# A change to a kernel

A Trainium2 kernel in raw Bass. Each change is traced through the code before it is run; then its result is given, and at the end why.

## The inputs

The reference program's inputs, by name, type and shape:

~~~text
x: float32 [8, 512, 256]
ctx_768: float32 [8, 1024, 192]
L0_xattn_w_q: float32 [256, 1024]
L0_xattn_w_kv: float32 [192, 2048]
L0_xattn_w_out: float32 [1024, 256]
L0_xattn_b_out: float32 [256]
L0_ffn_Wr: float32 [256, 8]
L0_ffn_br: float32 [8]
L0_ffn_W1: float32 [8, 256, 256]
L0_ffn_b1: float32 [8, 256]
L0_ffn_W2: float32 [8, 256, 256]
L0_ffn_b2: float32 [8, 256]
L1_xattn_q_w: float32 [256, 256]
L1_xattn_q_b: float32 [256]
L1_xattn_k_w: float32 [256, 192]
L1_xattn_k_b: float32 [256]
L1_xattn_v_w: float32 [256, 192]
L1_xattn_v_b: float32 [256]
L1_xattn_o_w: float32 [256, 256]
L1_xattn_o_b: float32 [256]
L1_ffn_W_in: float32 [256, 1024]
L1_ffn_b_in: float32 [1024]
L1_ffn_W_out: float32 [1024, 256]
L1_ffn_b_out: float32 [256]
~~~

## The kernel

This version passes the check below. Parts that the changes do not touch are left out, as marked.

~~~python
from contextlib import ExitStack
import concourse.bass as bass
from concourse import mybir
F32 = mybir.dt.float32
F32R = mybir.dt.float32r
I32 = mybir.dt.int32
U32 = mybir.dt.uint32
ALU = mybir.AluOpType
ACT = mybir.ActivationFunctionType
AX = mybir.AxisListType
P = 128
B, NQ, D = 8, 512, 256
NK, DC = 1024, 192
DC1 = DC - P
QT = NQ // P
KT = NK // P
DCH = D // P
EPS = 1e-5
# ... lines 19 to 25 stand in the diff
NG, GH = 4, 4
QD = 32
JQ = D // HD1
SCALE1 = HD1 ** -0.5
FF = 1024
FFT = FF // P
MAGIC = 12582912.0
TINY = 1e-8
GBLK = B * QT
class Pair:
    def __init__(self, b, p, half, parity):
        self.g = b * NP + p
        self.p = p
        self.set = parity
        self.loads = b * (NP // 2) + half + 1
def pair(b, p):
    return Pair(b, p, p // 2, p % 2)
def pair_in_loop(b, h, u):
    return Pair(b, 2 * h + 1 + u, h + (u + 1) // 2, (1 + u) % 2)
def normalise_rows(nc, dve, xb, stats, mv, veps, rstd, xn, s_ln, s_rstd, b, count):
    for qt in range(QT):
        nc.vector.bn_stats(stats[:, qt, :], xb[qt]).then_inc(s_ln, 1)
    dve.wait_ge(s_ln, 14 * b + 4)
    nc.vector.memset(veps[:], 0.0).then_inc(s_ln, 1)
    for qt in range(QT):
        nc.vector.bn_aggr(mv[:, qt, :], stats[:, qt, :]).then_inc(s_ln, 1)
    dve.wait_ge(s_ln, 14 * b + 9)
    nc.vector.tensor_scalar(veps[:], mv[:, :, 1], EPS, None, ALU.add).then_inc(s_ln, 1)
    dve.wait_ge(s_rstd, count)
    for qt in range(QT):
        nc.vector.tensor_scalar(xn[:, qt, :], xb[qt], mv[:, qt, 0:1], rstd[:, qt:qt + 1],
                                ALU.subtract, ALU.mult).then_inc(s_ln, 1)
def first_attention(nc, x_sb, ident, ones, mhalf, d):
    with ExitStack() as ctx:
        def sb(name, shape, dt=F32):
            return ctx.enter_context(nc.sbuf_tensor("a0_" + name, shape, dt))
        def psum(name, shape):
            return ctx.enter_context(nc.psum_tensor("a0_" + name, shape, F32))
        def sem(name):
            return ctx.enter_context(nc.semaphore("a0_" + name))
        ctxT = sb("ctxT", [P, 2, NK])
        wv = sb("wv", [P, 2, H0 * HD0])
        wq = sb("wq", [P, 2, DCH, P])
        wk = sb("wk", [P, 2, 2, P])
        wout = sb("wout", [P, NP, D])
        bout = sb("bout", [P, D])
        stats = sb("stats", [P, QT, 6])
        mv = sb("mv", [P, QT, 2])
        veps = sb("veps", [P, QT])
        rstd = sb("rstd", [P, QT])
        xn = sb("xn", [P, QT, D])
        xnT = sb("xnT", [P, DCH, NQ])
        v_all = sb("v_all", [P, KT, H0 * HD0])
        v_pair = sb("v_pair", [P, 2, KT, P])
        k_hh = sb("k_hh", [P, 2, 2, NK], F32R)
        k_lm = sb("k_lm", [P, 2, 2, NK], F32R)
# ... lines 82 to 91 stand in the diff
        ps_o = psum("o", [P, NQ])
        ps_x = psum("x", [P, NQ])
        s_const = sem("const")
        s_ctx = sem("ctx_loaded")
        s_w = [sem("w_loaded0"), sem("w_loaded1")]
        s_vp = [sem("v_pair0"), sem("v_pair1")]
        s_ln = sem("ln_steps")
        s_rstd = sem("rstd")
        s_bias = sem("bias_added")
        s_tr = sem("transposed")
        s_xnT = sem("xnT_ready")
        s_vps = sem("v_projected")
        s_va = sem("v_kept_by_act")
        s_vd = sem("v_kept_by_dve")
        s_kq = sem("kq_projected")
        s_hi = sem("kq_split_hi")
# ... lines 108 to 113 stand in the diff
        s_exp = sem("exp_done")
        s_pv = sem("pv_done")
        s_acc = sem("sums_added")
        s_sel = sem("selectors")
        s_oraw = sem("o_raw_kept")
        s_den = sem("den_done")
        s_rec = sem("recip_done")
        s_ot = sem("oT_ready")
        s_out = sem("out_projected")
        s_x = sem("x_updated")
        block = ctx.enter_context(nc.Block())
        @block.sync
        def _(sp):
            sp.dma_start(ident[:], d["ident"]).then_inc(s_const, 16)
            for b in range(B):
                sp.dma_start(x_sb[:, b * QT:(b + 1) * QT, :],
                             d["x"].rearrange("(t p) f -> p t f", p=P)[:, b * QT:(b + 1) * QT, :]
                             ).then_inc(s_const, 16)
            sp.dma_start(wv[:, 0, :], d["wv"][0:P, :]).then_inc(s_const, 16)
            sp.dma_start(wv[0:DC1, 1, :], d["wv"][P:DC, :]).then_inc(s_const, 16)
            sp.dma_start(wout[:], d["wout"].rearrange("(h p) f -> p h f", p=P)).then_inc(s_const, 16)
            sp.dma_start(bout[:], d["bout"]).then_inc(s_const, 16)
            def load_w(pr, col):
                u = pr.set
                sp.dma_start(wq[:, u], d["wq"][bass.ds(col, 1)].rearrange("a (c k) n -> k (a c) n", k=P)
                             ).then_inc(s_w[u], 16)
                sp.dma_start(wk[:, u, 0, :], d["wk"][bass.ds(col, 1), 0:P, :].rearrange("a k n -> k (a n)")
                             ).then_inc(s_w[u], 16)
                sp.dma_start(wk[0:DC1, u, 1, :],
                             d["wk"][bass.ds(col, 1), P:DC, :].rearrange("a k n -> k (a n)")
                             ).then_inc(s_w[u], 16)
# ... lines 145 to 161 stand in the diff
                load_next(pair(b, 1))
# ... lines 163 to 171 stand in the diff
                    keys = slice(n * 512, (n + 1) * 512)
# ... lines 173 to 196 stand in the diff
                                   ident[:], start=True, stop=True)
                mm.then_inc(s_mrow, 1)
# ... lines 199 to 207 stand in the diff
            def probs_v(pr, t):
                pe.wait_ge(s_exp, KT * pr.g + t + 1)
                for hd in range(2):
                    mm = pe.matmul(ps_o[hd * HD0:(hd + 1) * HD0, :],
                                   v_pair[:, pr.set, t, hd * HD0:(hd + 1) * HD0], prob[:, t % RING, hd, :],
# ... lines 213 to 305 stand in the diff
                u = nx.set
                act.wait_ge(s_kq, 3 * nx.g + 2)
                for hd in range(2):
                    rows = slice(hd * HD0, (hd + 1) * HD0)
                    nc.scalar.copy(k_hh[rows, u, hd, :], ps_m[rows, :, :].rearrange("p a n -> p (a n)")).then_inc(s_hi, 1)
# ... lines 311 to 357 stand in the diff
                    dve.wait_ge(s_hi, 8 * nx.g + 1 + hd)
                    rows = slice(hd * HD0, (hd + 1) * HD0)
                    nc.vector.tensor_tensor(k_lm[0:HD0, u, hd, :],
                                            ps_m[rows, :, :].rearrange("p a n -> p (a n)"),
                                            k_hh[rows, u, hd, :], ALU.subtract).then_inc(s_lo, 1)
                for hd in range(2):
                    dve.wait_ge(s_hi, 8 * nx.g + 3 + hd)
# ... lines 365 to 379 stand in the diff
                nc.vector.tensor_tensor(oT[:, pr.p, :] if isinstance(pr.p, int) else
                                        oT[:, bass.ds(pr.p, 1), :].rearrange("p a n -> p (a n)"),
                                        o_raw[:], recip[:], ALU.mult).then_inc(s_ot, 1)
# ... lines 383 to 452 stand in the diff
            return ctx.enter_context(nc.sbuf_tensor("e_" + name, shape, dt))
        def psum(name, shape):
            return ctx.enter_context(nc.psum_tensor("e_" + name, shape, F32))
        def sem(name):
            return ctx.enter_context(nc.semaphore("e_" + name))
        x8 = sb("x8", [B, D])
        st8 = sb("st8", [B, 6])
        mv8 = sb("mv8", [B, 2])
        ve8 = sb("ve8", [B, 1])
        rs8 = sb("rs8", [B, 1])
        xn8 = sb("xn8", [B, D])
        x8T = sb("x8T", [P, DCH, B])
        wr = sb("wr", [P, DCH, NE])
        br = sb("br", [B, NE])
        logits = sb("logits", [B, NE])
        top = sb("top", [B, 8])
        chosen = sb("chosen", [B, 8], U32)
        chosen_row = sb("chosen_row", [1, B * 8], U32)
        stats = sb("stats", [P, QT, 6])
        mv = sb("mv", [P, QT, 2])
        veps = sb("veps", [P, QT])
        rstd = sb("rstd", [P, QT])
        xn = sb("xn", [P, QT, D])
        xnT = sb("xnT", [P, DCH, B * NQ])
        w1 = sb("w1", [P, 2, 2, DCH, D])
# ... lines 478 to 482 left out
        ps_tr = psum("tr", [P, DCH, NQ])
        ps_h = psum("h", [P, 2, NQ])
        ps_y = psum("y", [P, QT, 512])
        s_const = sem("const")
# ... lines 487 to 491 left out
        s_ln = sem("ln_steps")
        s_rstd = sem("rstd")
        s_tr = sem("transposed")
        s_xnT = sem("xnT_ready")
# ... lines 496 to 500 left out
        s_x = sem("x_updated")
        block = ctx.enter_context(nc.Block())
        @block.sync
        def _(sp):
            sp.dma_start(wr[:], d["wr"].rearrange("(c k) n -> k c n", k=P)).then_inc(s_const, 16)
            sp.dma_start(br[:], d["br"]).then_inc(s_const, 16)
            sp.dma_start(x8[:], x_sb[0:1, 0:GBLK:QT, :]).then_inc(s_x8, 16)
# ... lines 508 to 510 left out
            with sp.Fori(0, B // 2) as i:
                for u in range(2):
                    sp.wait_ge(s_x, QT * (2 * i + u - 2) + 2 * QT)
                    for k in range(2):
                        e = sp.value_load(chosen_row[0:1, bass.ds((2 * i + u) * 8 + k, 1)],
                                          min_val=0, max_val=NE - 1)
                        one = bass.ds(e, 1)
# ... lines 518 to 526 left out
        def _(pe):
            pe.wait_ge(s_rt, 4)
            for c in range(DCH):
                mm = pe.transpose(ps_y[:, 0, c * B:(c + 1) * B], xn8[:, c * P:(c + 1) * P], ident[0:B, 0:B])
            mm.then_inc(s_re, 1)
            pe.wait_ge(s_rt, 5)
            pe.wait_ge(s_const, 32)
            for c in range(DCH):
                mm = pe.matmul(ps_y[0:B, 1, 0:NE], x8T[:, c, :], wr[:, c, :], start=(c == 0), stop=(c == DCH - 1))
            mm.then_inc(s_re, 1)
            with pe.Fori(0, B) as b:
                pe.wait_ge(s_ln, 14 * (b + 1))
                pe.wait_ge(s_xnT, b)
                for c in range(DCH):
                    for qt in range(QT):
                        mm = pe.transpose(ps_tr[:, c, qt * P:(qt + 1) * P], xn[:, qt, c * P:(c + 1) * P], ident[:])
                mm.then_inc(s_tr, 1)
            pe.wait_ge(s_rt, 8)
            with pe.Fori(0, B // 2) as i:
                for u in range(2):
                    b = 2 * i + u
                    pe.wait_ge(s_xnT, b + 1)
                    pe.wait_ge(s_w[u], 128 * (i + 1))
                    for k in range(2):
                        for ft in range(FT):
                            n = 2 * k + ft
                            pe.wait_ge(s_g, 4 * b + n - 1 if n > 0 else 4 * b)
                            for c in range(DCH):
# ... lines 555 to 559 left out
                    pe.wait_ge(s_x, QT * b)
# ... lines 561 to 566 left out
        def _(act):
            with act.Fori(0, B) as b:
                act.wait_ge(s_tr, b + 1)
                nc.scalar.copy(xnT[:, :, bass.ds(b * NQ, NQ)], ps_tr[:]).then_inc(s_xnT, 1)
# ... lines 571 to 581 left out
        def _(dve):
# ... lines 583 to 587 left out
            nc.vector.tensor_scalar(ve8[:], mv8[:, 1:2], EPS, None, ALU.add).then_inc(s_rt, 1)
# ... lines 589 to 594 left out
            dve.wait_ge(s_const, 32)
            nc.vector.tensor_tensor(logits[:], ps_y[0:B, 1, 0:NE], br[:], ALU.add).then_inc(s_rt, 1)
# ... lines 597 to 600 left out
            with dve.Fori(0, B) as b:
                xb = [x_sb[:, bass.ds(b * QT + qt, 1), :].rearrange("p a f -> p (a f)") for qt in range(QT)]
                dve.wait_ge(s_tr, b)
                normalise_rows(nc, dve, xb, stats, mv, veps, rstd, xn, s_ln, s_rstd, b, b + 1)
            with dve.Fori(0, B) as b:
                for qt in range(QT):
# ... lines 607 to 610 left out
                    nc.vector.scalar_tensor_tensor(xq, ps_y[:, qt, 0:D], 0.5, xq, ALU.mult, ALU.add
                                                   ).then_inc(s_x, 1)
        @block.gpsimd
        def _(pool):
            pool.wait_ge(s_rt, 3)
            nc.gpsimd.tensor_tensor(rs8[:], ve8[:], mhalf[0:B, 0:1], ALU.pow).then_inc(s_rp, 1)
            with pool.Fori(0, B) as b:
                pool.wait_ge(s_ln, 14 * b + 10)
                nc.gpsimd.tensor_tensor(rstd[:], veps[:], mhalf[:, 0:QT], ALU.pow).then_inc(s_rstd, 1)
            with pool.Fori(0, B // 2) as i:
                for u in range(2):
# ... lines 622 to 630 left out
                    xb = x_sb[:, bass.ds(b * QT, QT), :]
                    nc.gpsimd.tensor_tensor(xb, xb, bias[:].unsqueeze(1).to_broadcast([P, QT, D]),
                                            ALU.subtract).then_inc(s_bt, 1)
def second_attention(nc, x_sb, ident, mhalf, d, x_dram):
    with ExitStack() as ctx:
        def sb(name, shape, dt=F32):
            return ctx.enter_context(nc.sbuf_tensor("a1_" + name, shape, dt))
        def psum(name, shape):
            return ctx.enter_context(nc.psum_tensor("a1_" + name, shape, F32))
        def sem(name):
            return ctx.enter_context(nc.semaphore("a1_" + name))
        RB = 3
        ctxT = sb("ctxT", [P, 2, NK])
        wqp = sb("wqp", [P, DCH, NG, P])
        wvp = sb("wvp", [P, 2, NG, P])
        wv = sb("wv", [P, 2, D])
# ... lines 647 to 651 left out
        stats = sb("stats", [P, QT, 6])
        mv = sb("mv", [P, QT, 2])
        veps = sb("veps", [P, QT])
        rstd = sb("rstd", [P, QT])
        xn = sb("xn", [P, QT, D])
        xnT = sb("xnT", [P, DCH, NQ])
        v_all = sb("v_all", [P, KT, H1, QD])
# ... lines 659 to 664 left out
        prob = sb("prob", [P, RB, GH, NQ])
# ... lines 666 to 668 left out
        oT = sb("oT", [P, DCH, NQ])
        mhalfs = sb("mhalves", [P, 2, QT, GH, 2])
        mcol = sb("mcol", [P, 2, QT, GH])
        ps_t = [psum(f"t{i}", [P, 2, NQ]) for i in range(2)]
        ps_m = psum("m", [P, 2, 512])
        ps_o = psum("o", [P, NQ])
        ps_x = psum("x", [P, NQ])
        s_const = sem("const")
        s_ctx = sem("ctx_loaded")
        s_ln = sem("ln_steps")
        s_rstd = sem("rstd")
        s_bias = sem("bias_added")
        s_tr = sem("transposed")
        s_xnT = sem("xnT_ready")
        s_vps = sem("v_projected")
        s_vk = sem("v_kept")
        s_kq = sem("vq_projected")
        s_hi = sem("vq_split_hi")
        s_lo = sem("vq_split_lo")
        s_st = [sem("stacked0"), sem("stacked1")]
        s_sel = sem("selectors")
        s_mx = sem("max_scores")
        s_max = sem("max_taken")
        s_mc = sem("max_combined")
        s_mrow = sem("max_rows")
        s_mkept = sem("max_rows_kept")
        s_qk = sem("scores")
        s_exp = sem("exp_done")
        s_pv = sem("pv_done")
        s_oraw = sem("o_raw_kept")
        s_rec = sem("recip_done")
        s_on = sem("o_normalised")
        s_otr = sem("o_transposed")
        s_ot = sem("oT_ready")
        s_out = sem("out_projected")
        s_x = sem("x_updated")
# ... lines 705 to 743 left out
        def _(pe):
            def project(G, n):
                for k in range(2):
                    keys = slice(k * 512, (k + 1) * 512)
                    pe.matmul(ps_m[:, k, :], wvp[:, 0, n, :], ctxT[:, 0, keys], start=True, stop=False)
                    pe.matmul(ps_m[:, k, :], wvp[0:DC1, 1, n, :], ctxT[0:DC1, 1, keys],
                              start=False, stop=True).then_inc(s_kq, 1)
                pe.matmul(ps_x[:], wqp[:, 0, n, :], xnT[:, 0, :], start=True, stop=False)
                pe.matmul(ps_x[:], wqp[:, 1, n, :], xnT[:, 1, :], start=False, stop=True).then_inc(s_kq, 1)
            def max_scores(G, u, c):
# ... lines 754 to 763 left out
            def max_rows(G, u):
                pe.wait_ge(s_mc, G + 1)
                for qt in range(QT):
                    mm = pe.matmul(ps_x[3 * QD:3 * QD + GH, qt * P:(qt + 1) * P], mcol[:, u, qt, :], ident[:],
                                   start=True, stop=True)
                mm.then_inc(s_mrow, 1)
            def scores(G, u, t, j):
                keys = slice(t * P, (t + 1) * P)
                if t > 0:
                    pe.wait_ge(s_exp, 2 * KT * G + 2 * t + j - 1)
                for h in range(2):
                    mm = pe.matmul(ps_t[j][:, h, :], vs[:, u, 2 * j + h, keys], qs[:, u, 2 * j + h, :],
                                   start=True, stop=True)
                mm.then_inc(s_qk, 1)
            def probs_v(G, n, t):
                pe.wait_ge(s_exp, 2 * KT * G + 2 * t + 2)
                for h in range(GH):
                    mm = pe.matmul(ps_o[QD * h:QD * (h + 1), :], v_all[:, t, GH * n + h, :],
                                   prob[:, t % RB, h, :], start=(t == 0), stop=(t == KT - 1))
                mm.then_inc(s_pv, 1)
            def attend(b, n, loads):
# ... lines 785 to 844 left out
        def _(act):
            def exps(G, t, j):
# ... lines 847 to 849 left out
                else:
                    last = max(s for s in range(KT) if s % RB == t)
# ... lines 852 to 854 left out
            def split_high(b, n):
                G, u = NG * b + n, n % 2
                act.wait_ge(s_st[u], STACK * (2 * b + n // 2))
                act.wait_ge(s_kq, 3 * G + 2)
                nc.scalar.activation(vh[:, u, :], ps_m[:].rearrange("p a n -> p (a n)"), ACT.Identity,
                                     bias=bvp[:, n:n + 1]).then_inc(s_hi, 1)
                act.wait_ge(s_kq, 3 * G + 3)
                nc.scalar.activation(qh[:, u, :], ps_x[:], ACT.Identity, bias=bqp[:, n:n + 1]).then_inc(s_hi, 1)
            def keep_max_rows(G, u):
                act.wait_ge(s_mrow, G + 1)
                nc.scalar.copy(qs[3 * QD:3 * QD + GH, u, :, :],
                               ps_x[3 * QD:3 * QD + GH, :].unsqueeze(1).to_broadcast([GH, GH, NQ])
                               ).then_inc(s_mkept, 1)
            act.wait_ge(s_const, 16 * NCONST)
            act.wait_ge(s_sel, 2 * GH + 5)
            with act.Fori(0, B) as b:
# ... lines 871 to 876 left out
                for n in range(NG):
                    G = NG * b + n
# ... lines 879 to 888 left out
        def _(dve):
            def split_low(b, n):
                G, u = NG * b + n, n % 2
                dve.wait_ge(s_st[u], STACK * (2 * b + n // 2))
                dve.wait_ge(s_hi, 2 * G + 1)
                nc.vector.scalar_tensor_tensor(vl[:, u, :], ps_m[:].rearrange("p a n -> p (a n)"),
                                               bvp[:, n:n + 1], vh[:, u, :], ALU.add, ALU.subtract
                                               ).then_inc(s_lo, 1)
                dve.wait_ge(s_hi, 2 * G + 2)
                nc.vector.scalar_tensor_tensor(ql[:, u, :], ps_x[:], bqp[:, n:n + 1], qh[:, u, :],
                                               ALU.add, ALU.subtract).then_inc(s_lo, 1)
            def take_max(G, u, c):
                qt, h, k = c // (2 * GH), c // 2 % GH, c % 2
                dve.wait_ge(s_mx, CMB * G + c + 1)
                nc.vector.tensor_reduce(mhalfs[:, u, qt, h, k:k + 1], ps_m[:, k, :], AX.X, ALU.max
                                        ).then_inc(s_max, 1)
# ... lines 905 to 908 left out
            def keep_o(G, n):
                dve.wait_ge(s_pv, KT * (G + 1) + RB)
                dve.wait_ge(s_on, G)
                nc.vector.transpose(o_rows[:].rearrange("p j f -> p (j f)"), ps_o[:]).then_inc(s_oraw, 1)
                dve.wait_ge(s_oraw, G + 1)
                nc.vector.reciprocal(recip[:], o_rows[:, :, HD1]).then_inc(s_rec, 1)
                dve.wait_ge(s_rec, G + 1)
                nc.vector.tensor_tensor(o_n[:, n, :].rearrange("p (j f) -> p j f", j=JQ), o_rows[:, :, 0:HD1],
                                        recip[:].unsqueeze(2).to_broadcast([P, JQ, HD1]), ALU.mult
                                        ).then_inc(s_on, 1)
# ... lines 919 to 928 left out
            with dve.Fori(0, B) as b:
# ... lines 930 to 940 left out
                for n in range(NG):
                    G = NG * b + n
# ... lines 943 to 974 left out
def quantised_layer(nc, ident, ones, mhalf, d, x_dram, out):
    x_view = x_dram.rearrange("(t p) f -> p t f", p=P)
    out_view = out.rearrange("(t p) f -> p t f", p=P)
    with ExitStack() as ctx:
        def sb(name, shape, dt=F32, to=ctx):
            return to.enter_context(nc.sbuf_tensor("f_" + name, shape, dt))
        def psum(name, shape, to=ctx):
            return to.enter_context(nc.psum_tensor("f_" + name, shape, F32))
        def sem(name):
            return ctx.enter_context(nc.semaphore("f_" + name))
        hid = sb("hid", [P, FFT, B * NQ])
        wout = sb("wout", [P, FFT, D])
# ... lines 987 to 1027 left out
            xnT = sb("xnT", [P, DCH, B * NQ], to=ab)
# ... lines 1029 to 1031 left out
                xn = sb("xn", [P, QT, D], to=a)
                stats = sb("stats", [P, QT, 6], to=a)
                mv = sb("mv", [P, QT, 2], to=a)
                veps = sb("veps", [P, QT], to=a)
                rstd = sb("rstd", [P, QT], to=a)
# ... lines 1037 to 1045 left out
                s_rstd = sem("rstd")
# ... lines 1047 to 1185 left out
        s_hi = sem("h_int_steps")
# ... lines 1187 to 1249 left out
def build(nc, d, out, phases=4):
    with ExitStack() as ctx:
        def sb(name, shape, to=ctx):
            return to.enter_context(nc.sbuf_tensor(name, shape, F32))
        ident = sb("ident", [P, P])
# ... lines 1255 to 1264 left out
            x_sb = sb("x_sb", [P, GBLK, D], resident)
# ... lines 1266 to 1322 left out
~~~

## The check

Each version is built for the chip and then run in the instruction-level simulator with its race detector on. The run must end, and the outputs must be finite and agree with the reference within bounds. A version can fail by a data race, a semaphore race, a deadlock, NaN or inf, wrong values, a read of memory that it has not written, or a refusal by the build. The simulator fills memory that was never written with NaN and refuses most reads of bytes that still belong to an earlier tile.

## Change 1, to the kernel above

~~~diff
--- before.py
+++ after.py
@@ -19,7 +19,8 @@
 H0, HD0 = 16, 64
 NP = H0 // 2
 SCALE0 = HD0 ** -0.5
-RING = 3
+MS = 4 * QT
+RING = 4
 NE = 8
 FT = D // P
 H1, HD1 = 16, 16
@@ -82,10 +83,11 @@
         q_hl = sb("q_hl", [P, 2, 2, NQ], F32R)
         q_hm = sb("q_hm", [P, 2, 2, NQ], F32R)
         prob = sb("prob", [P, RING, 2, NQ])
-        psum_acc = sb("prob_sum", [P, 2, NQ])
+        prob_sum = sb("prob_sum", [P, 2, 2, NQ])
         o_raw = sb("o_raw", [P, NQ])
         recip = sb("recip", [P, NQ])
         oT = sb("oT", [P, NP, NQ])
+        mhalves = sb("mhalves", [P, QT, 2, 2])
         mcol = sb("mcol", [P, 2, QT, 2])
         ps_t = [psum(f"t{i}", [P, 2, NQ]) for i in range(2)]
         ps_m = psum("m", [P, 2, 512])
@@ -108,6 +110,7 @@
         s_lo = sem("kq_split_lo")
         s_mx = sem("max_scores")
         s_max = sem("max_taken")
+        s_mcol = sem("max_of_halves")
         s_mrow = sem("max_rows")
         s_mkept = sem("max_rows_kept")
         s_qk = sem("scores")
@@ -145,17 +148,16 @@
             def load_next(nx):
                 sp.wait_ge(s_kq, 3 * nx.g - 3)
                 load_w(nx, nx.p)
-                sp.wait_ge(s_pv, KT * (nx.g - 1) + RING)
+                sp.wait_ge(s_pv, KT * nx.g)
                 sp.dma_start(v_pair[:, nx.set], v_all[:, :, bass.ds(nx.p * P, P)]).then_inc(s_vp[nx.set], 16)
-            with sp.Fori(0, B) as b:
-                first = pair(b, 0)
-                sp.wait_ge(s_kq, 3 * NP * b)
+            def load_batch(b):
                 sp.dma_start(ctxT[:, 0, :], d["ctxT"][bass.ds(b, 1), 0:P, :].rearrange("a k n -> k (a n)")
                              ).then_inc(s_ctx, 16)
                 sp.dma_start(ctxT[0:DC1, 1, :],
                              d["ctxT"][bass.ds(b, 1), P:DC, :].rearrange("a k n -> k (a n)")
                              ).then_inc(s_ctx, 16)
-                load_w(first, 0)
+                load_w(pair(b, 0), 0)
+            def batch(b, last):
                 sp.wait_ge(s_va, KT // 2 * (b + 1))
                 sp.wait_ge(s_vd, KT // 2 * (b + 1))
                 sp.dma_start(v_pair[:, 0], v_all[:, :, 0:P]).then_inc(s_vp[0], 16)
@@ -163,9 +165,23 @@
                 with sp.Fori(0, NP // 2 - 1) as h:
                     load_next(pair_in_loop(b, h, 1))
                     load_next(pair_in_loop(b, h, 2))
+                if not last:
+                    sp.wait_ge(s_kq, 3 * NP * (b + 1))
+                    load_batch(b + 1)
+            load_batch(0)
+            with sp.Fori(0, B - 1) as b:
+                batch(b, False)
+            batch(B - 1, True)
         @block.tensor
         def _(pe):
-            def project(g, pr):
+            def turn_queries(b):
+                pe.wait_ge(s_ln, 14 * (b + 1))
+                for c in range(DCH):
+                    for qt in range(QT):
+                        mm = pe.transpose(ps_m[:, c, qt * P:(qt + 1) * P], xn[:, qt, c * P:(c + 1) * P],
+                                          ident[:])
+                mm.then_inc(s_tr, 1)
+            def project(pr, before):
                 pe.wait_ge(s_w[pr.set], 48 * pr.loads)
                 u = pr.set
                 for n in range(2):
@@ -173,24 +189,24 @@
                     pe.matmul(ps_m[:, n, :], wk[:, u, 0, :], ctxT[:, 0, keys], start=True, stop=False)
                     pe.matmul(ps_m[:, n, :], wk[0:DC1, u, 1, :], ctxT[0:DC1, 1, keys],
                               start=False, stop=True).then_inc(s_kq, 1)
+                if before is not None:
+                    pe.wait_ge(s_rec, before.g + 1)
                 pe.matmul(ps_x[:], wq[:, u, 0, :], xnT[:, 0, :], start=True, stop=False)
                 pe.matmul(ps_x[:], wq[:, u, 1, :], xnT[:, 1, :], start=False, stop=True).then_inc(s_kq, 1)
             def max_scores(pr, c):
-                qt, hd = c // 2, c % 2
+                hd, qt, n = c // (MS // 2), c // 2 % QT, c % 2
                 u = pr.set
                 if c == 0:
                     pe.wait_ge(s_lo, 4 * pr.g + 2)
                     pe.wait_ge(s_hi, 8 * pr.g + 4)
-                else:
-                    pe.wait_ge(s_max, 8 * pr.g + c)
-                if c == 1:
-                    pe.wait_ge(s_hi, 8 * pr.g + 6)
-                for n in range(2):
-                    mm = pe.matmul(ps_m[:, n, :], q_hl[0:HD0, u, hd, qt * P:(qt + 1) * P],
-                                   k_hh[0:HD0, u, hd, n * 512:(n + 1) * 512], start=True, stop=True)
-                mm.then_inc(s_mx, 1)
+                elif c >= 2:
+                    pe.wait_ge(s_max, MS * pr.g + c - 1)
+                if c == MS // 2:
+                    pe.wait_ge(s_hi, 8 * pr.g + 5)
+                pe.matmul(ps_m[:, n, :], q_hl[0:HD0, u, hd, qt * P:(qt + 1) * P],
+                          k_hh[0:HD0, u, hd, n * 512:(n + 1) * 512], start=True, stop=True).then_inc(s_mx, 1)
             def max_rows(pr):
-                pe.wait_ge(s_max, 8 * pr.g + 8)
+                pe.wait_ge(s_mcol, pr.g + 1)
                 pe.wait_ge(s_lo, 4 * pr.g + 4)
                 for qt in range(QT):
                     mm = pe.matmul(ps_x[HD0:HD0 + 2, qt * P:(qt + 1) * P], mcol[:, pr.set, qt, :],
@@ -199,9 +215,16 @@
             def scores(pr, t):
                 u = pr.set
                 keys = slice(t * P, (t + 1) * P)
+                if t == 0:
+                    pe.wait_ge(s_hi, 8 * pr.g + 8)
+                if t >= 2:
+                    pe.wait_ge(s_exp, KT * pr.g + t - 1)
                 for hd in range(2):
                     pe.matmul(ps_t[t % 2][:, hd, :], k_hh[:, u, hd, keys], q_hl[:, u, hd, :],
                               start=True, stop=False)
+                for hd in range(2):
+                    if t == 0:
+                        pe.wait_ge(s_mkept, 2 * pr.g + 1 + hd)
                     mm = pe.matmul(ps_t[t % 2][:, hd, :], k_lm[0:HD0 + 2, u, hd, keys],
                                    q_hm[0:HD0 + 2, u, hd, :], start=False, stop=True)
                 mm.then_inc(s_qk, 1)
@@ -213,93 +236,100 @@
                                    start=(t == 0), stop=(t == KT - 1))
                 mm.then_inc(s_pv, 1)
             def denominators(pr):
-                pe.wait_ge(s_acc, (KT - 1) * (pr.g + 1) + 2)
+                pe.wait_ge(s_acc, (KT - 1) * (pr.g + 2))
                 for hd in range(2):
                     mm = pe.matmul(ps_x[hd * HD0:(hd + 1) * HD0, :], ones[:, 0:HD0],
-                                   psum_acc[:, hd, :], start=True, stop=True)
+                                   prob_sum[:, pr.set, hd, :], start=True, stop=True)
                 mm.then_inc(s_den, 1)
-            def attend(pr, before, nx):
-                pe.wait_ge(s_hi, 8 * pr.g + 8)
-                pe.wait_ge(s_mkept, 2 * pr.g + 2)
-                combos = {3: [0], 4: [1], 5: [2, 3], 6: [4, 5], 7: [6, 7]}
-                for t in range(KT):
-                    scores(pr, t)
-                    if t == 0 and nx is not None:
-                        project(pr.g, nx)
-                    if t == 1:
-                        pe.wait_ge(s_vp[pr.set], 16 * pr.loads)
-                        pe.wait_ge(s_oraw, pr.g)
-                    if t == 3 and before is not None:
-                        if nx is not None:
-                            pe.wait_ge(s_lo, 4 * nx.g + 4)
-                        denominators(before)
-                    if t >= 1:
-                        probs_v(pr, t - 1)
+            def attend(pr, before, nx, turned=None):
+                steps = {2: range(0, 1), 3: range(1, 4), 4: range(4, 8), 5: range(8, 12), 6: range(12, 16)}
+                scores(pr, 0)
+                if turned is not None:
+                    turn_queries(turned)
+                scores(pr, 1)
+                if before is not None:
+                    denominators(before)
+                if turned is not None:
+                    pe.wait_ge(s_xnT, turned + 1)
+                    pe.wait_ge(s_ctx, 32 * (turned + 1))
+                if nx is not None:
+                    project(nx, before)
+                pe.wait_ge(s_vp[pr.set], 16 * pr.loads)
+                pe.wait_ge(s_oraw, pr.g)
+                for t in range(1, KT):
+                    probs_v(pr, t - 1)
+                    if t + 1 < KT:
+                        scores(pr, t + 1)
                     if nx is not None:
-                        for c in combos.get(t, []):
+                        for c in steps.get(t, []):
                             max_scores(nx, c)
                 probs_v(pr, KT - 1)
                 if nx is not None:
-                    if before is not None:
-                        pe.wait_ge(s_rec, before.g + 1)
                     max_rows(nx)
-            pe.sem_inc(s_pv, RING)
-            pe.wait_ge(s_const, 16 * (B + 5))
-            pe.wait_ge(s_sel, 4)
-            with pe.Fori(0, B) as b:
-                pe.wait_ge(s_ln, 14 * (b + 1))
-                for c in range(DCH):
-                    for qt in range(QT):
-                        mm = pe.transpose(ps_t[0][:, c, qt * P:(qt + 1) * P], xn[:, qt, c * P:(c + 1) * P],
-                                          ident[:])
-                mm.then_inc(s_tr, 1)
-                pe.wait_ge(s_xnT, b + 1)
-                pe.wait_ge(s_ctx, 32 * (b + 1))
-                first = pair(b, 0)
-                project(first.g, first)
-                for t in range(KT):
-                    if t >= 2:
-                        s = s_va if t % 2 == 0 else s_vd
-                        pe.wait_ge(s, KT // 2 * b + t // 2)
-                    for n in range(2):
-                        cols = slice(n * 512, (n + 1) * 512)
-                        pe.matmul(ps_t[t % 2][:, n, :], ctxT[:, 0, t * P:(t + 1) * P], wv[:, 0, cols],
-                                  start=True, stop=False)
-                        mm = pe.matmul(ps_t[t % 2][:, n, :], ctxT[0:DC1, 1, t * P:(t + 1) * P],
-                                       wv[0:DC1, 1, cols], start=False, stop=True)
-                    mm.then_inc(s_vps, 1)
-                    if t >= 2:
-                        max_scores(first, t - 2)
-                max_scores(first, 6)
-                max_scores(first, 7)
-                max_rows(first)
+            def project_v(b, t):
+                if t >= 2:
+                    pe.wait_ge(s_va if t % 2 == 0 else s_vd, KT // 2 * b + t // 2)
+                for n in range(2):
+                    cols = slice(n * 512, (n + 1) * 512)
+                    pe.matmul(ps_t[t % 2][:, n, :], ctxT[:, 0, t * P:(t + 1) * P], wv[:, 0, cols],
+                              start=True, stop=False)
+                    mm = pe.matmul(ps_t[t % 2][:, n, :], ctxT[0:DC1, 1, t * P:(t + 1) * P],
+                                   wv[0:DC1, 1, cols], start=False, stop=True)
+                mm.then_inc(s_vps, 1)
+            def project_out(b):
+                pe.wait_ge(s_ot, NP * (b + 1))
+                for qt in range(QT):
+                    bank = ps_o[:] if qt < 2 else ps_m[:, 0, :]
+                    for hp in range(NP):
+                        mm = pe.matmul(bank[:, qt % 2 * D:(qt % 2 + 1) * D], oT[:, hp, qt * P:(qt + 1) * P],
+                                       wout[:, hp, :], start=(hp == 0), stop=(hp == NP - 1))
+                    mm.then_inc(s_out, 1)
+                pe.wait_ge(s_x, QT * (b + 1))
+            def batch(b, last):
                 pe.wait_ge(s_va, KT // 2 * (b + 1))
                 pe.wait_ge(s_vd, KT // 2 * (b + 1))
-                attend(first, None, pair(b, 1))
+                attend(pair(b, 0), None, pair(b, 1))
                 with pe.Fori(0, NP // 2 - 1) as h:
                     for u in range(2):
                         attend(pair_in_loop(b, h, u), pair_in_loop(b, h, u - 1), pair_in_loop(b, h, u + 1))
-                attend(pair(b, NP - 1), pair(b, NP - 2), None)
-                pe.wait_ge(s_rec, NP * b + NP - 1)
-                denominators(pair(b, NP - 1))
-                pe.wait_ge(s_ot, NP * (b + 1))
-                for qt in range(QT):
-                    for hp in range(NP):
-                        mm = pe.matmul(ps_t[qt // 2][:, qt % 2, 0:D], oT[:, hp, qt * P:(qt + 1) * P],
-                                       wout[:, hp, :], start=(hp == 0), stop=(hp == NP - 1))
-                    mm.then_inc(s_out, 1)
-                pe.wait_ge(s_x, QT * (b + 1))
+                if last:
+                    attend(pair(b, NP - 1), pair(b, NP - 2), None)
+                    pe.wait_ge(s_rec, NP * b + NP - 1)
+                    denominators(pair(b, NP - 1))
+                else:
+                    attend(pair(b, NP - 1), pair(b, NP - 2), pair(b + 1, 0), turned=b + 1)
+                    for t in range(KT):
+                        if t == 2:
+                            pe.wait_ge(s_mkept, 2 * NP * (b + 1) + 2)
+                            denominators(pair(b, NP - 1))
+                        project_v(b + 1, t)
+                project_out(b)
+            pe.sem_inc(s_pv, KT)
+            pe.sem_inc(s_den, 2)
+            pe.wait_ge(s_const, 16 * (B + 5))
+            pe.wait_ge(s_sel, 4)
+            turn_queries(0)
+            pe.wait_ge(s_xnT, 1)
+            pe.wait_ge(s_ctx, 32)
+            first = pair(0, 0)
+            project(first, None)
+            for t in range(KT):
+                project_v(0, t)
+                if t >= 1:
+                    max_scores(first, 2 * t - 2)
+                    max_scores(first, 2 * t - 1)
+            max_scores(first, MS - 2)
+            max_scores(first, MS - 1)
+            max_rows(first)
+            with pe.Fori(0, B - 1) as b:
+                batch(b, False)
+            batch(B - 1, True)
         @block.scalar
         def _(act):
             def exps(pr, t):
                 act.wait_ge(s_qk, KT * pr.g + t + 1)
-                if t >= RING:
-                    act.wait_ge(s_pv, KT * pr.g + t - RING + 1 + RING)
-                    act.wait_ge(s_acc, (KT - 1) * pr.g + max(t - RING, 1) + 2)
-                else:
-                    last = max(s for s in range(KT) if s % RING == t)
-                    act.wait_ge(s_pv, KT * pr.g - KT + last + 1 + RING)
-                    act.wait_ge(s_acc, (KT - 1) * pr.g - (KT - 1) + last + 2)
+                act.wait_ge(s_pv, KT * (pr.g + 1) + t - RING + 1)
+                act.wait_ge(s_acc, (KT - 1) * (pr.g + 1) + (max(t - RING, 1) if t >= RING else t - RING + 1))
                 nc.scalar.activation(prob[:, t % RING], ps_t[t % 2][:, :, :], ACT.Exp,
                                      scale=SCALE0).then_inc(s_exp, 1)
             def split_high(nx):
@@ -311,47 +341,70 @@
                 act.wait_ge(s_kq, 3 * nx.g + 3)
                 for hd in range(2):
                     nc.scalar.copy(q_hl[0:HD0, u, hd, :], ps_x[hd * HD0:(hd + 1) * HD0, :]).then_inc(s_hi, 1)
-            def stack_high(nx):
+            def stack_k_high(nx, hd):
                 u = nx.set
-                act.wait_ge(s_hi, 8 * nx.g + 4)
-                for hd in range(2):
-                    nc.scalar.copy(k_hh[(1 - hd) * HD0:(2 - hd) * HD0, u, hd, :],
-                                   k_hh[hd * HD0:(hd + 1) * HD0, u, hd, :]).then_inc(s_hi, 1)
-                for hd in range(2):
-                    nc.scalar.copy(q_hm[0:HD0, u, hd, :], q_hl[0:HD0, u, hd, :]).then_inc(s_hi, 1)
+                act.wait_ge(s_hi, 8 * nx.g + 1 + hd)
+                nc.scalar.copy(k_hh[(1 - hd) * HD0:(2 - hd) * HD0, u, hd, :],
+                               k_hh[hd * HD0:(hd + 1) * HD0, u, hd, :]).then_inc(s_hi, 1)
+            def stack_q_high(nx, hd):
+                u = nx.set
+                act.wait_ge(s_hi, 8 * nx.g + 3 + hd)
+                nc.scalar.copy(q_hm[0:HD0, u, hd, :], q_hl[0:HD0, u, hd, :]).then_inc(s_hi, 1)
             def keep_max_rows(nx):
                 act.wait_ge(s_mrow, nx.g + 1)
                 for hd in range(2):
                     nc.scalar.copy(q_hm[HD0:HD0 + 2, nx.set, hd, :], ps_x[HD0:HD0 + 2, :]).then_inc(s_mkept, 1)
-            def attend(pr, nx):
+            def attend(pr, nx, turned=None):
                 for t in range(KT):
                     exps(pr, t)
-                    if nx is not None and t == 0:
+                    if nx is None:
+                        continue
+                    if t == 0 and turned is not None:
+                        keep_turned(turned)
+                    if t == 1:
                         split_high(nx)
-                    if nx is not None and t == 1:
-                        stack_high(nx)
+                    if t in (3, 4):
+                        stack_k_high(nx, 4 - t)
+                    if t in (5, 6):
+                        stack_q_high(nx, t - 5)
                 if nx is not None:
                     keep_max_rows(nx)
-            with act.Fori(0, B) as b:
+            def keep_turned(b):
                 act.wait_ge(s_tr, b + 1)
-                nc.scalar.copy(xnT[:], ps_t[0][:]).then_inc(s_xnT, 1)
-                first = pair(b, 0)
-                split_high(first)
-                stack_high(first)
-                for t in range(0, KT, 2):
-                    act.wait_ge(s_vps, KT * b + t + 1)
-                    if t == 0:
-                        act.wait_ge(s_vp[0], 16 * (NP // 2) * b)
-                        act.wait_ge(s_vp[1], 16 * (NP // 2) * b)
-                    nc.scalar.copy(v_all[:, t, :], ps_t[0][:].rearrange("p a n -> p (a n)")).then_inc(s_va, 1)
-                keep_max_rows(first)
-                attend(first, pair(b, 1))
+                nc.scalar.copy(xnT[:], ps_m[:]).then_inc(s_xnT, 1)
+            def keep_v(b, t):
+                act.wait_ge(s_vps, KT * b + t + 1)
+                nc.scalar.copy(v_all[:, t, :], ps_t[0][:].rearrange("p a n -> p (a n)")).then_inc(s_va, 1)
+            def batch(b, last):
+                attend(pair(b, 0), pair(b, 1))
                 with act.Fori(0, NP // 2 - 1) as h:
                     for u in range(2):
                         attend(pair_in_loop(b, h, u), pair_in_loop(b, h, u + 1))
-                attend(pair(b, NP - 1), None)
+                if last:
+                    attend(pair(b, NP - 1), None)
+                else:
+                    attend(pair(b, NP - 1), pair(b + 1, 0), turned=b + 1)
+                    act.wait_ge(s_vp[0], 16 * (NP // 2) * (b + 1))
+                    act.wait_ge(s_vp[1], 16 * (NP // 2) * (b + 1))
+                    for t in range(0, KT, 2):
+                        keep_v(b + 1, t)
+            keep_turned(0)
+            first = pair(0, 0)
+            split_high(first)
+            for hd in (1, 0):
+                stack_k_high(first, hd)
+            for hd in range(2):
+                stack_q_high(first, hd)
+            for t in range(0, KT, 2):
+                keep_v(0, t)
+            keep_max_rows(first)
+            with act.Fori(0, B - 1) as b:
+                batch(b, False)
+            batch(B - 1, True)
         @block.vector
         def _(dve):
+            def rows_of(b):
+                return [x_sb[:, bass.ds(b * QT + qt, 1), :].rearrange("p a f -> p (a f)") for qt in range(QT)]
             def split_low(nx):
                 u = nx.set
                 for hd in range(2):
@@ -365,15 +418,19 @@
                     nc.vector.tensor_tensor(q_hl[HD0:P, u, hd, :], ps_x[hd * HD0:(hd + 1) * HD0, :],
                                             q_hl[0:HD0, u, hd, :], ALU.subtract).then_inc(s_lo, 1)
             def take_max(nx, c):
-                dve.wait_ge(s_mx, 8 * nx.g + c + 1)
-                nc.vector.tensor_reduce(mcol[:, nx.set, c // 2, c % 2:c % 2 + 1], ps_m[:, :, :],
-                                        AX.XY, ALU.max).then_inc(s_max, 1)
+                dve.wait_ge(s_mx, MS * nx.g + c + 1)
+                hd, qt, n = c // (MS // 2), c // 2 % QT, c % 2
+                nc.vector.tensor_reduce(mhalves[:, qt, hd, n:n + 1], ps_m[:, n, :],
+                                        AX.X, ALU.max).then_inc(s_max, 1)
+            def join_max(nx):
+                dve.wait_ge(s_max, MS * (nx.g + 1))
+                nc.vector.tensor_reduce(mcol[:, nx.set], mhalves[:], AX.X, ALU.max).then_inc(s_mcol, 1)
             def keep_o(pr):
-                dve.wait_ge(s_pv, KT * (pr.g + 1) + RING)
+                dve.wait_ge(s_pv, KT * (pr.g + 2))
                 dve.wait_ge(s_ot, pr.g)
                 nc.vector.tensor_copy(o_raw[:], ps_o[:]).then_inc(s_oraw, 1)
             def normalise(pr):
-                dve.wait_ge(s_den, pr.g + 1)
+                dve.wait_ge(s_den, pr.g + 3)
                 nc.vector.reciprocal(recip[:], ps_x[:]).then_inc(s_rec, 1)
                 dve.wait_ge(s_rec, pr.g + 1)
                 dve.wait_ge(s_oraw, pr.g + 1)
@@ -383,70 +440,97 @@
             def attend(before, nx):
                 if before is not None:
                     keep_o(before)
+                    normalise(before)
                 if nx is not None:
                     split_low(nx)
-                if before is not None:
-                    normalise(before)
-                if nx is not None:
-                    for c in range(8):
+                    for c in range(MS):
                         take_max(nx, c)
+                    join_max(nx)
+            def keep_v(b, t):
+                dve.wait_ge(s_vps, KT * b + t + 1)
+                nc.vector.tensor_copy(v_all[:, t, :], ps_t[1][:].rearrange("p a n -> p (a n)")
+                                      ).then_inc(s_vd, 1)
+            def batch(b, last):
+                if not last:
+                    dve.wait_ge(s_tr, b + 1)
+                    normalise_rows(nc, dve, rows_of(b + 1), stats, mv, veps, rstd, xn, s_ln, s_rstd,
+                                   b + 1, b + 2)
+                attend(None, pair(b, 1))
+                with dve.Fori(0, NP // 2 - 1) as h:
+                    attend(pair_in_loop(b, h, -1), pair_in_loop(b, h, 1))
+                    attend(pair_in_loop(b, h, 0), pair_in_loop(b, h, 2))
+                attend(pair(b, NP - 2), None if last else pair(b + 1, 0))
+                keep_o(pair(b, NP - 1))
+                if not last:
+                    dve.wait_ge(s_vp[0], 16 * (NP // 2) * (b + 1))
+                    dve.wait_ge(s_vp[1], 16 * (NP // 2) * (b + 1))
+                    keep_v(b + 1, 1)
+                normalise(pair(b, NP - 1))
+                if not last:
+                    for t in range(3, KT, 2):
+                        keep_v(b + 1, t)
+                dve.wait_ge(s_bias, b + 1)
+                xb = rows_of(b)
+                for qt in range(QT):
+                    dve.wait_ge(s_out, QT * b + qt + 1)
+                    bank = ps_o[:] if qt < 2 else ps_m[:, 0, :]
+                    nc.vector.tensor_tensor(xb[qt], bank[:, qt % 2 * D:(qt % 2 + 1) * D], xb[qt],
+                                            ALU.add).then_inc(s_x, 1)
             dve.wait_ge(s_const, 16 * (B + 5))
             for hd in range(2):
                 for u in range(2):
                     nc.vector.tensor_scalar(k_lm[HD0:HD0 + 2, u, hd, :],
                                             ident[HD0:HD0 + 2, HD0 + hd:HD0 + hd + 1].to_broadcast([2, NK]),
                                             -1.0, None, ALU.mult).then_inc(s_sel, 1)
-            with dve.Fori(0, B) as b:
-                xb = [x_sb[:, bass.ds(b * QT + qt, 1), :].rearrange("p a f -> p (a f)") for qt in range(QT)]
-                normalise_rows(nc, dve, xb, stats, mv, veps, rstd, xn, s_ln, s_rstd, b, b + 1)
-                first = pair(b, 0)
-                split_low(first)
-                for t in range(KT):
-                    if t % 2:
-                        dve.wait_ge(s_vps, KT * b + t + 1)
-                        if t == 1:
-                            dve.wait_ge(s_vp[0], 16 * (NP // 2) * b)
-                            dve.wait_ge(s_vp[1], 16 * (NP // 2) * b)
-                        nc.vector.tensor_copy(v_all[:, t, :], ps_t[1][:].rearrange("p a n -> p (a n)")
-                                              ).then_inc(s_vd, 1)
-                    if t >= 2:
-                        take_max(first, t - 2)
-                take_max(first, 6)
-                take_max(first, 7)
-                attend(None, pair(b, 1))
-                with dve.Fori(0, NP // 2 - 1) as h:
-                    attend(pair_in_loop(b, h, -1), pair_in_loop(b, h, 1))
-                    attend(pair_in_loop(b, h, 0), pair_in_loop(b, h, 2))
-                attend(pair(b, NP - 2), None)
-                keep_o(pair(b, NP - 1))
-                normalise(pair(b, NP - 1))
-                for qt in range(QT):
-                    dve.wait_ge(s_out, QT * b + qt + 1)
-                    if qt == 0:
-                        dve.wait_ge(s_bias, b + 1)
-                    nc.vector.tensor_tensor(xb[qt], ps_t[qt // 2][:, qt % 2, 0:D], xb[qt],
-                                            ALU.add).then_inc(s_x, 1)
+            normalise_rows(nc, dve, rows_of(0), stats, mv, veps, rstd, xn, s_ln, s_rstd, 0, 1)
+            first = pair(0, 0)
+            split_low(first)
+            for t in range(KT):
+                if t % 2:
+                    keep_v(0, t)
+                if t >= 1:
+                    take_max(first, 2 * t - 2)
+                    take_max(first, 2 * t - 1)
+            take_max(first, MS - 2)
+            take_max(first, MS - 1)
+            join_max(first)
+            with dve.Fori(0, B - 1) as b:
+                batch(b, False)
+            batch(B - 1, True)
         @block.gpsimd
         def _(pool):
-            pool.sem_inc(s_acc, 2)
-            pool.wait_ge(s_const, 16 * (B + 5))
-            with pool.Fori(0, B) as b:
+            def rstd_of(b):
                 pool.wait_ge(s_ln, 14 * b + 10)
                 nc.gpsimd.tensor_tensor(rstd[:], veps[:], mhalf[:, 0:QT], ALU.pow).then_inc(s_rstd, 1)
+            def add_bias(b):
                 pool.wait_ge(s_ln, 14 * b + 14)
                 xb = x_sb[:, bass.ds(b * QT, QT), :]
                 nc.gpsimd.tensor_tensor(xb, xb, bout[:].unsqueeze(1).to_broadcast([P, QT, D]),
                                         ALU.add).then_inc(s_bias, 1)
-                with pool.Fori(0, NP) as p:
-                    g = b * NP + p
-                    for t in range(1, KT):
-                        pool.wait_ge(s_exp, KT * g + t + 1)
-                        if t == 1:
-                            pool.wait_ge(s_den, g)
-                        else:
-                            pool.wait_ge(s_acc, (KT - 1) * g + t + 1)
-                        nc.gpsimd.tensor_tensor(psum_acc[:], prob[:, (t - 1) % RING] if t == 1 else psum_acc[:],
-                                                prob[:, t % RING], ALU.add).then_inc(s_acc, 1)
+            def add_probs(g, u):
+                acc = prob_sum[:, u]
+                for t in range(1, KT):
+                    pool.wait_ge(s_exp, KT * g + t + 1)
+                    if t == 1:
+                        pool.wait_ge(s_den, g + 1)
+                    else:
+                        pool.wait_ge(s_acc, (KT - 1) * (g + 1) + t - 1)
+                    nc.gpsimd.tensor_tensor(acc, prob[:, (t - 1) % RING] if t == 1 else acc,
+                                            prob[:, t % RING], ALU.add).then_inc(s_acc, 1)
+            def batch(b, last):
+                if not last:
+                    rstd_of(b + 1)
+                    add_bias(b + 1)
+                with pool.Fori(0, NP // 2) as h:
+                    for u in range(2):
+                        add_probs(b * NP + 2 * h + u, u)
+            pool.sem_inc(s_acc, KT - 1)
+            pool.wait_ge(s_const, 16 * (B + 5))
+            rstd_of(0)
+            add_bias(0)
+            with pool.Fori(0, B - 1) as b:
+                batch(b, False)
+            batch(B - 1, True)
 def experts(nc, x_sb, ident, mhalf, d):
     with ExitStack() as ctx:
         def sb(name, shape, dt=F32):
~~~

### Trace

1. Hunks in order.
- Constants: `MS = 16`, `RING` 3 to 4.
- `prob` gets 4 slots, `prob_sum` gets two sets, `mhalves` [P,4,2,2] and `s_mcol` are new.
- SP: new `s_pv` threshold; `load_batch(b + 1)` moves to the end of batch b.
- PE: `turn_queries` writes `ps_m`; `project` waits on `s_rec`; `max_scores` takes 16 single-bank steps; `max_rows` waits on `s_mcol`.
- `scores` gains waits on `s_hi`, `s_exp`, `s_mkept`; `denominators`, `attend`, `project_v` are reordered; `project_out` writes `ps_o` and `ps_m[:, 0, :]`; presets `s_pv` 8, `s_den` 2.
- ACT: new `exps` thresholds, split stacking, `keep_turned` reads `ps_m`.
- DVE: `take_max`, `join_max`, normalisation one batch ahead, residual add from the new banks.
- Pool: preset `s_acc` 7, `add_probs` per set, bias one batch ahead.

2. Space, in bytes per partition. x_sb 32768, ctxT 8192, wv 8192, wq 2048, wk 2048, wout 8192, bout 1024, xn 4096, xnT 4096, v_all 32768, v_pair 8192, k_hh 16384, k_lm 16384, q_hl 8192, q_hm 8192, prob 16384, prob_sum 8192, o_raw 2048, recip 2048, oT 16384 give 205824. Small tiles add 288 and `ident` 512: 206624. The Trainium skill, "SBUF — State Buffer", gives about 208 KiB usable. The margin is about 6,200 bytes; `ones` and `mhalf` are allocated in lines left out. PSUM stays at 2+2+2+1+1 = 8 banks.

3. Ring of `prob`. Probs_v(g,t) brings `s_pv` to 8(g+1)+t+1; Pool add t brings `s_acc` to 7(g+1)+t. Does `exps` overwrite a live slot? g=0,t=0 waits 5 and 4, met by the presets. g=0,t=4 waits 9 and 8: probs_v(0,0) and add 1, both readers of slot 0. g=1,t=0 waits 13 and 11: probs_v(0,4), add 4. g=63,t=7 waits 516 and 451: tile 3's readers. All match.

4. `prob_sum`. Add t=1 writes the set first. It waits `s_den >= g + 1`; denominators(g-2) brings `s_den` to 2+(g-1) = g+1. `denominators` waits 7(g+2), the seventh add: 14 for g=0. `normalise` waits g+3, which is denominators(g). The set is `u` = p%2 on both sides.

5. `ps_t`. `scores` for t>=2 waits `KT * pr.g + t - 1`, exp t-2 of the same tile. For t=0,1 the previous probs_v(7) waited on all eight exps, and the batch start waits on `s_va`, `s_vd`. The two open groups use banks `hd` 0 and 1, so one `start=True` does not clear the other's bits. `project_v` t=2 waits `s_va` 4b+1, t=3 waits `s_vd` 4b+1, the copies out of that tile.

6. Max path. Step c writes bank c%2 and waits `s_max >= 16g + c - 1`, the read of step c-2. c=0 waits `s_lo` 4g+2 and `s_hi` 8g+4, covering both banks for c=1 as well. c=8 needs `k_hh[0:64, u, 1]`; `stack_k_high(nx, 4 - t)` at t=3 has hd=1 and is increment 8g+5. The `steps` cover 0..15, so `mhalves` is fully written before `join_max` passes 16(g+1). The next `take_max` follows `s_mx`, which follows PE's `s_mcol` wait. Shapes agree: [P,4,2,2] reduces over X to [P,4,2].

7. `ps_x` sequence in attend(g): `keep_max_rows` reads, closed by `s_mkept` 2g+2 in scores(g,0); `denominators(before)` writes; `reciprocal` reads; `project` waits `s_rec` before.g+1; `max_rows(nx)` waits `s_lo` 4·nx.g+4. At batch end `s_mkept >= 16(b+1)+2` precedes denominators(7). For `before` None at b>0, `s_ot >= 8b` in the previous `project_out` covers the reciprocal. No gap here.

8. `turn_queries(b+1)` into `ps_m`. The last readers, take_max of pair 7, lie behind `s_mcol` in max_rows(7). `project` follows `s_xnT >= turned + 1`. `xn` is rewritten after `s_tr >= b + 1`. `add_bias(b+1)` waits 14(b+1)+14, the last read of those rows.

9. SP. `s_pv >= 8g` is the end of pair g-2, the last user of that `v_pair` set: 16 for g=2. `load_batch(1)` waits `s_kq` 24, the projection of pair 7, issued after project_v(0) read `ctxT`. The Trainium skill, "TensorE: Matmul & The Clock Gate", states that matmuls finish in program order. PE waits `s_w[0]` 48·5 for pair(1,0), the fifth load. ACT and DVE wait `s_vp` 64 before rewriting `v_all`, and SP adds to `s_vp[0]` only after their eight copies.

10. Cycles? Prologue: PE max 0 needs `s_lo` 2; DVE `split_low` needs only `s_hi`; keep_v(0,3) needs `s_vps` 4, which follows max 2,3, needing `s_max` 1,2, already taken. In attend(7): ACT exp 0, `keep_turned`, exp 1, `split_high`; PE scores 0, transposes, scores 1, denominators, `s_xnT`, project. At batch end DVE normalise(7) needs denominators(7) at t=2, which needs `s_mkept` 18 and `s_acc` 63, neither dependent on DVE's later work. Every wait is reachable.

11. `project_out`. Earlier readers are closed: `s_ot >= 8` follows `keep_o(7)` on `ps_o`, and `s_mcol` covers `ps_m`. The new layout is `bank = ps_o[:] if qt < 2 else ps_m[:, 0, :]`. `ps_o` is [128,512] fp32, 2048 bytes, one bank. qt=0 writes columns 0:256, qt=1 columns 256:512, all 128 partitions. Before the change each qt had its own bank, `ps_t[qt // 2][:, qt % 2, 0:D]`.

12. Is the DVE read of qt=0 kept apart from the PE writes of qt=1? For b=0, PE brings `s_out` to 1 after the eight matmuls of qt=0 and issues qt=1 with no wait; `pe.wait_ge(s_x, QT * (b + 1))` stands after the loop. DVE runs `dve.wait_ge(s_out, QT * b + qt + 1)`, value 1, and reads `ps_o[:, 0:256]`. No semaphore orders that read against the writes to `ps_o[:, 256:512]` in either direction. The Trainium skill, "PSUM — Partial Sum Buffer", states that two engines on one bank and quadrant collide even at disjoint columns. The same holds for qt=2 (read at `s_out` 3) against qt=3 in bank 0 of `ps_m`. The `start=True` of qt=1 clears bits, not data, so values alone are unharmed; the pair is an unordered bank conflict in every batch, first at the end of batch 0.

13. Weighing. Steps 3 to 10 close on quoted waits, and the printed space total fits with about 6,200 bytes for unprinted tiles, which leaves a small chance of refusal at build. The missing order of step 12 is in the program on every schedule, and nothing found precedes it. The forecast is that the race detector stops the run at `project_out(0)` on the shared bank of `ps_o`.

Verdict before the run: it fails with a data race (chance of passing: 22 in 100).

### Result

The version failed with a data race.

~~~text
PsumBankConflict: PSUM bank conflict (core 0): DVE READ(a0_o) and the earlier PE WRITE(a0_o) both use PSUM bank 6, partitions 0-31, and nothing orders them: the earlier instruction is PE instruction #730 and engine DVE is only synchronized with PE instructions through #722.
Prior Instruction I-1304 :  PE Matmult out=[dt.float32@a0_o_set+256:[[512, 128], [1, 256]]] in=[dt.float32@a0_wout_set+1792:[[2048, 128], [1, 256]], dt.float32@a0_oT_set+3712:[[4096, 128], [1, 128]]] start_tensor_calc=False stop_tensor_calc=True tile_size=(128, 128) tile_position=(0, 0)  update:S[a0_out_projected]++1
Current Instruction I-3393 : DVE TensorTensor out=[dt.float32@x_sb_set:R[DVE_tmp_3398][[8192, 128], [1, 256]]] in=[dt.float32@a0_o_set:[[512, 128], [1, 256]], dt.float32@x_sb_set:R[DVE_tmp_3398][[8192, 128], [1, 256]]] op=AluOpType.add  update:S[a0_x_updated]++1
~~~

## Trying a fix

Step 12 found this fault. PE #730 is the last matmul of qt=1, in columns 256:512 of `a0_o`; the DVE add reads columns 0:256 with only #722, the end of qt=0, counted. DVE must count both halves of a bank before reading either.

~~~diff
--- before.py
+++ after.py
@@ -473,5 +473,5 @@
                 xb = rows_of(b)
                 for qt in range(QT):
-                    dve.wait_ge(s_out, QT * b + qt + 1)
+                    dve.wait_ge(s_out, QT * b + qt // 2 * 2 + 2)
                     bank = ps_o[:] if qt < 2 else ps_m[:, 0, :]
                     nc.vector.tensor_tensor(xb[qt], bank[:, qt % 2 * D:(qt % 2 + 1) * D], xb[qt],
~~~

DVE now waits for 2, 2, 4, 4 above `QT * b`, so each bank is read only after its second group, in every batch. The `ps_m` pair is mended too. PE issues all four groups before its `s_x` wait, so no cycle arises and no space is added. The remaining risk is a fault after the end of batch 0 that this one hid; steps 3 to 10 make that unlikely. Chance of passing: 84 in 100.

The patched version passed the check.

The run confirms that the changed wait clears the report and that nothing hidden behind it fails the check; the patched version was not run on a chip. It cures the fault: neither bank is read until PE has finished both groups in it. The cause's "must count both halves" is too strong: a bank per qt, with `ps_x` and `ps_m[:, 1, :]`, would also do. Given up is the overlap of each bank's first add with its second group.

## Why change 1 failed

The deciding rule is in the Trainium skill, "PSUM — Partial Sum Buffer": two engines that access one bank and quadrant at the same time collide, even at disjoint columns. The old kernel released its reads per qt as well, protected by one bank per qt in `ps_t[qt // 2][:, qt % 2, 0:D]`.

On a chip the fault is real wherever the accesses overlap in time: that page reports status 1004 and mostly wrong data for the reader (not run).

The trace in hindsight. Steps 11 and 12 decided it.

Step 12's "values alone are unharmed" holds only for `start=True`; by the PSUM page a colliding reader mostly gets wrong data. The space total of 206624 bytes and the margin of about 6,200 recompute.

Step 2 rested on left-out lines for `ones` and `mhalf`; the build went through, which settles space. The second conflict, qt=2 against qt=3 in `ps_m[:, 0, :]`, was not reported; the same edited line orders it in the patched version. That version changes nothing else, so its pass bears out the orders of steps 3 to 10 in the simulator.

To carry over. When a change moves matmul outputs between PSUM tensors, work out the bank of each output slice, and check that no VectorE or ScalarE access released per slice shares a bank and quadrant with a later slice that PE writes with no order between the two. Disjoint columns do not separate them.
